# A change to a kernel

A Trainium2 kernel in raw Bass. Each change is traced through the code before it is run; then its result is given, and at the end why.

## The inputs

From the reference program:

~~~python
kernel_name = 'mk_metaformer_d1_conv_nchw256_r2_adef15'
~~~

The reference program's inputs, by name, type and shape:

~~~text
x: float32 [16, 128, 32, 32]
L0_conv_W_qkv: float32 [384, 128]
L0_conv_W_out: float32 [128, 128]
L0_conv_b_out: float32 [128]
L0_conv_g_norm: float32 [128]
L0_conv_g_out: float32 [128]
L0_ffn_gate_w: float32 [128, 8]
L0_ffn_gate_b: float32 [8]
L0_ffn_W1: float32 [8, 128, 256]
L0_ffn_b1: float32 [8, 256]
L0_ffn_W2: float32 [8, 256, 128]
L0_ffn_b2: float32 [8, 128]
~~~

## The kernel

This version passes the check below. Parts that the changes do not touch are left out, as marked.

~~~python
from contextlib import ExitStack
import concourse.bass as bass
from concourse import mybir
ALU = mybir.AluOpType
ACT = mybir.ActivationFunctionType
X_AXIS = mybir.AxisListType.X
F32 = mybir.dt.float32
BF16 = mybir.dt.bfloat16
I32 = mybir.dt.int32
P = 128
BATCH, CH, TOK = 16, 128, 1024
TILES = TOK // P
HALF = TOK // 2
HT = HALF // P
HEADS, HEAD_DIM = 4, 32
EXPERTS, HIDDEN = 8, 256
KT = HIDDEN // P
LN_C_EPS, LN_T_EPS, RMS_EPS = 1e-6, 1e-5, 1e-12
GROUPS = (2,) * 8
MAX_GROUP = max(GROUPS)
FIRST = tuple(sum(GROUPS[:g]) for g in range(len(GROUPS)))
ROWS = 256
SUB = ROWS // P
BLOCKS = tuple(2 * TOK * size // ROWS + EXPERTS - 1 for size in GROUPS)
BLOCK0 = tuple(sum(BLOCKS[:g]) for g in range(len(GROUPS)))
MAX_BLOCKS, ALL_BLOCKS = max(BLOCKS), sum(BLOCKS)
MOST = MAX_GROUP * TOK // ROWS
CAP = MAX_GROUP * TOK + ROWS
REGION = EXPERTS * CAP + (EXPERTS - 1) * ROWS
WROW = 2 * HIDDEN + KT + CH + 2
B1_COL, B2_COL = 2 * HIDDEN, 2 * HIDDEN + KT
QKV = 3 * P + 2
RING = 6
VALUES = 4
X1_RING, XF_RING, BACK_RING, YG_RING, OUT_RING = 8, 2, 3, 16, 4
PERIOD = 32
PE_SLOT = {"X0": 0, "X1": 2, "Q0": 10, "Q1": 11, "Q2": 12, "Q3": 13, "Q4": 14, "Q5": 15, "Q6": 16, "Q7": 17,
           "KT": 23.5, "KB": 26.5, "C": 33, "T0": 34.5, "T1": 36.5, "CT": 37, "M": 40.5, "F0": 45, "F1": 46.5,
           "G0": 66, "G1": 68, "L": 72, "count": 84}
BANK_OF = {"X0": 2, "X1": 2, "Q0": 2, "Q1": 3, "Q2": 2, "Q3": 3, "Q4": 2, "Q5": 3, "Q6": 2, "Q7": 3, "KT": 0, "KB": 0,
           "C": 3, "T0": 1, "T1": 3, "CT": 0, "M": 0, "F0": 0, "F1": 1, "G0": 0, "G1": 2, "L": 1, "count": 2,
           "Y0": 3, "Y1": 1}
ACT_SLOT = {"x_tok0": 1, "x_tok1": 3, "qkv": 10.5, "exp_q": 26, "exp_k": 29.5, "q_ch0": 35.75, "q_ch1": 37.75,
            "ctx_t": 39, "square0": 45.75, "square1": 47.25, "xf_ch0": 67.25, "xf_ch1": 69.25, "exp": 76.5}
DVE_SLOT = {"bn1_0": 2.5, "bn1_1": 4.5, "stats1": 6, "k_part": 20, "q_max": 22, "q_shift": 23, "k_max": 25,
            "k_shift": 28, "q_sum": 28.25, "q_norm": 31, "ctx": 35, "mix": 42.5, "ss0": 47, "ss1": 48.5,
            "norm0": 52, "norm1": 54, "x1": 56, "bn2_0": 57.5, "bn2_1": 59, "stats2": 61, "xf0": 64, "xf1": 66,
            "scores": 74, "pick": 78.5, "place": 86, "table": 88}
POOL_SLOT = {"r1": 7.5, "rms": 50, "r2": 62, "send": 90}
LOAD_X = -10
UP, DOWN = 3.75, 7.5
BLOCK_AFTER, FETCH_AFTER, ADD = 112, 10, 5
def group_of(n):
    return max(g for g in range(len(GROUPS)) if FIRST[g] <= n)
def group_of_block(q):
    return max(g for g in range(len(GROUPS)) if BLOCK0[g] <= q)
def start_slot(g):
    ready = PERIOD * (FIRST[g] + GROUPS[g] - 1) + BLOCK_AFTER
    return ready if g == 0 else max(ready, start_slot(g - 1) + PERIOD * GROUPS[g - 1])
def block_slot(q):
    g = group_of_block(q)
    return start_slot(g) + 4 * PERIOD * GROUPS[g] * (q - BLOCK0[g]) // BLOCKS[g] / 4
def fetch_slot(n, t):
    g = group_of(n)
    done = start_slot(g) + PERIOD * GROUPS[g] + FETCH_AFTER
    turn = PERIOD * -(-(done - FETCH_AFTER) // PERIOD) + FETCH_AFTER
    return turn + PERIOD * (n - FIRST[g]) + 2 * t
def join_slot(n, h):
    return fetch_slot(n, (h + 1) * HT - 1) + ADD + 1
BLOCK_SLOT = [block_slot(q) for q in range(ALL_BLOCKS)]
FETCH_SLOT = [[fetch_slot(n, t) for t in range(TILES)] for n in range(BATCH)]
JOIN_SLOT = [[join_slot(n, h) for h in range(2)] for n in range(BATCH)]
END = max(FETCH_SLOT[BATCH - 1]) + 30
def bank_order():
    uses = [(PERIOD * n + PE_SLOT[name], n, name) for n in range(BATCH) for name in PE_SLOT if name in BANK_OF]
    uses += [(JOIN_SLOT[n][h], n, f"Y{h}") for n in range(BATCH) for h in range(2)]
    return sorted(uses)
def wait(eng, sem, value):
    if value > 0:
        eng.wait_ge(sem, value)
def uses_before(q, r):
    return (q - r + RING - 1) // RING
def build(nc, x, w_qkv, w_out, b_out, g_norm, g_out, gate_w, gate_b, w1, b1, w2, b2, out):
    x_dram = x.rearrange("b c h w -> (b c) (h w)")
    out_dram = out.rearrange("b c h w -> (b c) (h w)")
    rows_in = [nc.dram_tensor(f"rows_in{i}", [REGION, CH], F32, kind="Internal").ap() for i in range(2)]
    rows_out = [nc.dram_tensor(f"rows_out{i}", [MAX_BLOCKS * ROWS, CH], F32, kind="Internal").ap() for i in range(2)]
    experts = nc.dram_tensor("experts", [EXPERTS * P, WROW], F32, kind="Internal").ap()
    with ExitStack() as ctx:
        def sb(name, shape, dt=F32):
            return ctx.enter_context(nc.sbuf_tensor(name, shape, dt))
        def sem(name):
            return ctx.enter_context(nc.semaphore(name))
        ab = ctx.enter_context(nc.psum_tensor("ab", [P, 4, HALF], F32))
        h_ps = ctx.enter_context(nc.psum_tensor("h_ps", [P, 2, HALF], F32))
        t_ps = ctx.enter_context(nc.psum_tensor("t_ps", [P, HALF], F32))
        y_ps = ctx.enter_context(nc.psum_tensor("y_ps", [P, HALF], F32))
        ident = sb("ident", [P, P])
        ones = sb("ones", [P, P])
        ones_bf = sb("ones_bf", [P, P], BF16)
        before_bf = sb("before_bf", [P, P], BF16)
        zeros = sb("zeros", [P, ROWS * CH // P])
        head_mask = sb("head_mask", [P, P])
        minus_half = sb("minus_half", [P, TILES])
        rms_eps = sb("rms_eps", [P, TILES])
        rank = sb("rank", [P, EXPERTS])
        region_i = sb("region_i", [P, EXPERTS], I32)
        region = sb("region", [P, EXPERTS])
        full_i = sb("full_i", [P, MOST], I32)
        full = sb("full", [P, MOST])
        upto_i = sb("upto_i", [P, EXPERTS, EXPERTS], I32)
        upto = sb("upto", [P, EXPERTS, EXPERTS])
        block_i = sb("block_i", [P, MAX_BLOCKS], I32)
        block_no = sb("block_no", [P, MAX_BLOCKS])
        block_row = sb("block_row", [P, MAX_BLOCKS])
        g_norm_bc = sb("g_norm_bc", [P, P])
        g_out_bc = sb("g_out_bc", [P, P])
        b_out_bc = sb("b_out_bc", [P, P])
        gate_b_bc = sb("gate_b_bc", [P, EXPERTS])
        gate_w_sb = sb("gate_w_sb", [P, EXPERTS])
        w_mean = sb("w_mean", [P, 3])
        wqkv_raw = sb("wqkv_raw", [P, 3, P])
        wqkv_c = sb("wqkv_c", [P, 3, P])
        w_out_raw = sb("w_out_raw", [P, P])
        b1_raw = sb("b1_raw", [EXPERTS * KT, P])
        b1_t = sb("b1_t", [P, EXPERTS * KT])
        wqkv_t = sb("wqkv_t", [P, 3 * P])
        w_out_t = sb("w_out_t", [P, P])
        x_sb = sb("x_sb", [P, 2, TOK])
        x_tok = sb("x_tok", [P, 2, TILES, CH])
        bn1 = sb("bn1", [P, TILES, 6])
        st1 = sb("st1", [P, 5, TILES])
        r1 = sb("r1", [P, TILES])
        qkv = sb("qkv", [P, TILES, QKV])
        q_stat = sb("q_stat", [P, 3, TILES * HEADS])
        k_part = sb("k_part", [P, P])
        k_max = sb("k_max", [P, 1])
        k_diag = sb("k_diag", [P, P])
        k_recip = sb("k_recip", [P, 1])
        ctx_d = sb("ctx_d", [P, P])
        ctx_t = sb("ctx_t", [P, P])
        mix = sb("mix", [P, 2, P])
        q_ch = sb("q_ch", [P, 2, TOK])
        square = sb("square", [P, 2, HALF])
        ss = sb("ss", [P, 2, TILES])
        r_rms = sb("r_rms", [P, TILES])
        x1_tok = sb("x1_tok", [P, X1_RING, TILES, CH])
        bn2 = sb("bn2", [P, TILES, 6])
        st2 = sb("st2", [P, 6, TILES])
        r2 = sb("r2", [P, TILES])
        xf_tok = sb("xf_tok", [P, XF_RING, TILES, CH])
        xf_ch = sb("xf_ch", [P, TOK])
        gate = sb("gate", [P, 6, TILES, EXPERTS])
        gate_stat = sb("gate_stat", [P, 6, TILES])
        pick = sb("pick", [P, MAX_GROUP, 2, TILES, EXPERTS])
        picked = sb("picked", [P, TILES + 1, EXPERTS], BF16)
        place = sb("place", [P, TILES, EXPERTS])
        placed = sb("placed", [P, 2, TILES, EXPERTS])
        start_row = sb("start_row", [P, 2, EXPERTS])
        share = sb("share", [P, X1_RING, 2, TILES])
        row_of = sb("row_of", [P, X1_RING, 2, TILES], I32)
        row_back = sb("row_back", [P, BACK_RING, MAX_GROUP, 2, TILES], I32)
        row_f = sb("row_f", [P, MAX_GROUP, 2, TILES])
        tab = sb("tab", [P, 6, EXPERTS])
        tab_m = sb("tab_m", [P, EXPERTS, MOST])
        tab_e = sb("tab_e", [P, EXPERTS, EXPERTS])
        tab_b = sb("tab_b", [P, 2, MAX_BLOCKS, EXPERTS])
        tab_s = sb("tab_s", [P, 2, MAX_BLOCKS])
        moved = sb("moved", [P, MAX_GROUP, 2, TILES, EXPERTS])
        moved_by = sb("moved_by", [P, MAX_GROUP, 2, TILES])
        plan = sb("plan", [P, 2, 2 * MAX_BLOCKS + EXPERTS], I32)
        xb = sb("xb", [P, RING, SUB, CH])
        wb = sb("wb", [P, RING, WROW])
        xt = sb("xt", [P, 2, ROWS])
        hid = sb("hid", [P, 2, KT, ROWS])
        yb = sb("yb", [P, RING, SUB, CH])
        y_rows = sb("y_rows", [P, YG_RING, 2, CH])
        out_sb = sb("out_sb", [P, OUT_RING, HALF])
        s_load_qkv, s_load_small, s_experts = sem("load_qkv"), sem("load_small"), sem("experts_in_dram")
        s_spare = sem("spare_rows_zeroed")
        s_const, s_ident, s_before = sem("const_done"), sem("ident_done"), sem("before_done")
        s_index = sem("index_consts")
        s_wqkv, s_wtr, s_wready = sem("wqkv_centered"), sem("weights_transposed"), sem("weights_ready")
        s_x_in = [sem("x_in0"), sem("x_in1")]
        s_x_tr, s_x_tok = sem("x_transposed"), sem("x_tok_done")
        s_st1, s_r1 = sem("stats1_step"), sem("r1_done")
        s_qkv_mm, s_qkv = sem("qkv_product"), sem("qkv_scaled")
        s_q_max, s_k_part = sem("q_max"), sem("k_part_max")
        s_q_sub, s_k_sub = sem("q_shifted"), sem("k_shifted")
        s_kt_mm, s_k_max, s_kb_mm = sem("k_max_transposed"), sem("k_max_step"), sem("k_max_spread")
        s_exp_q, s_exp_k = sem("exp_q_done"), sem("exp_k_done")
        s_q_sum, s_q_norm = sem("q_sum_step"), sem("q_normalised")
        s_c_mm, s_ctx = sem("context"), sem("context_step")
        s_ct_mm, s_ctx_t = sem("context_transposed"), sem("context_t_done")
        s_m_mm, s_mix = sem("mix_product"), sem("mix_done")
# ... lines 196 to 210 left out
        s_stored = [sem(f"block_stored{r}") for r in range(RING)]
        s_fetched = [sem(f"rows_fetched{r}") for r in range(YG_RING)]
        s_half, s_added = sem("first_share_added"), sem("both_shares_added")
        s_join, s_out_sb = sem("out_transposed"), sem("out_half_done")
        s_out = [sem(f"out_stored{r}") for r in range(OUT_RING)]
        ST1, ST2, GATE, PLACE, PLAN = 5, 7, 16, 5, 17
        WREADY = 4
        POOL_CONSTS = 6 + EXPERTS
        READ_OUT = {"F0": (s_y, 2, 1), "F1": (s_y, 2, 2), "X0": (s_x_tok, 2, 1), "X1": (s_x_tok, 2, 2),
# ... lines 220 to 226 left out
        for i, (_, n, name) in enumerate(order):
            last_read[n, name] = None, 0
            for _, m, other in reversed(order[:i]):
                if BANK_OF[other] == BANK_OF[name]:
                    s, per, k = READ_OUT[other]
                    last_read[n, name] = s, m * per + k
                    break
        def all_stored(eng, blocks):
            for r in range(RING):
                eng.wait_ge(s_stored[r], 16 * uses_before(blocks, r))
        def ticks():
            first = int(LOAD_X * 4)
            for tick in range(first, int(END * 4)):
                yield tick / 4
        block = ctx.enter_context(nc.Block())
        @block.sync
        def _(sp):
            def load_x(n):
                wait(sp, s_qkv_mm, (n - 1) * TILES)
                sp.dma_start(x_sb[:, n % 2, :], x_dram[n * P:(n + 1) * P, :]).then_inc(s_x_in[n % 2], 16)
            def values(at, count, top):
                _, got = nc.values_load_multi_w_load_instructions(
                    at, engines=[mybir.EngineType.SP], min_val=0, max_val=top,
                    skip_runtime_bounds_check_because="rows and experts are counted on the chip and clamped there")
                return got
            def zero_tails(p):
                sp.wait_ge(s_plan, PLAN * (p + 1))
                wait(sp, s_bt, BLOCK0[p - 1] if p > 0 else 0)
                first = 2 * MAX_BLOCKS
                for row in values(plan[0:1, p % 2, first:first + EXPERTS], EXPERTS, EXPERTS * CAP - ROWS):
                    sp.dma_start(rows_in[p % 2][bass.ds(row, ROWS), :].rearrange("(p s) c -> p (s c)", s=SUB),
                                 zeros[:, :]).then_inc(s_zeroed, 16)
            def load_block(q, rows):
                p = group_of_block(q)
                j, r = q - BLOCK0[p], q % RING
                if j == 0:
                    for n in range(FIRST[p], FIRST[p] + GROUPS[p]):
                        sp.wait_ge(s_sent[n % 4], 256 * (n // 4 + 1))
                    sp.wait_ge(s_zeroed, 16 * EXPERTS * (p + 1))
                if q == 0:
                    sp.wait_ge(s_experts, 16 * 5)
                    sp.wait_ge(s_spare, 16 * 2 * (EXPERTS - 1))
                if j % VALUES == 0:
                    some = min(VALUES, BLOCKS[p] - j)
                    rows[0] = values(plan[0:1, p % 2, j:j + some], some, REGION - ROWS)
                    rows[1] = values(plan[0:1, p % 2, MAX_BLOCKS + j:MAX_BLOCKS + j + some], some, (EXPERTS - 1) * P)
                wait(sp, s_bt, q - RING + 1)
                sp.dma_start(xb[:, r, :, :].rearrange("p s c -> p (s c)"),
                             rows_in[p % 2][bass.ds(rows[0][j % VALUES], ROWS), :].rearrange("(p s) c -> p (s c)", s=SUB)
                             ).then_inc(s_xb[r], 16)
                wait(sp, s_yb, q - RING + 1)
                sp.dma_start(wb[:, r, 0:B2_COL + CH],
                             experts[bass.ds(rows[1][j % VALUES], P), 0:B2_COL + CH]).then_inc(s_wb[r], 16)
            def store_block(q):
                p = group_of_block(q)
                j, r = q - BLOCK0[p], q % RING
                if j == 0 and p > 0:
                    wait(sp, s_added, TILES * FIRST[p - 1])
                sp.wait_ge(s_yb, q + 1)
                sp.dma_start(rows_out[p % 2][j * ROWS:(j + 1) * ROWS, :].rearrange("(p s) c -> p (s c)", s=SUB),
                             yb[:, r, :, :].rearrange("p s c -> p (s c)")).then_inc(s_stored[r], 16)
            def store_out(n, h):
                half = 2 * n + h
                sp.wait_ge(s_out_sb, half + 1)
                sp.dma_start(out_dram[n * P:(n + 1) * P, h * HALF:(h + 1) * HALF],
                             out_sb[:, half % OUT_RING, :]).then_inc(s_out[half % OUT_RING], 16)
            def load_experts():
                for k in range(KT):
                    sp.dma_start(wide[:, :, HIDDEN + k * CH:HIDDEN + (k + 1) * CH],
                                 w2[:, k * P:(k + 1) * P, :]).then_inc(s_experts, 16)
                sp.dma_start(wide[:, :, 0:HIDDEN], w1).then_inc(s_experts, 16)
                sp.dma_start(wide[:, :, B2_COL:B2_COL + CH],
                             b2.unsqueeze(1).broadcast_to((EXPERTS, P, CH))).then_inc(s_experts, 16)
                sp.wait_ge(s_wready, WREADY)
                sp.dma_start(wide[:, :, B1_COL:B2_COL].rearrange("e p k -> p e k"),
                             b1_t[:, :].rearrange("p (e k) -> p e k", k=KT)).then_inc(s_experts, 16)
                sp.wait_ge(s_const, POOL_CONSTS)
                for i in range(2):
                    for j in range(EXPERTS - 1):
                        spare = rows_in[i][EXPERTS * CAP + j * ROWS:EXPERTS * CAP + (j + 1) * ROWS, :]
                        sp.dma_start(spare.rearrange("(p s) c -> p (s c)", s=SUB), zeros[:, :]).then_inc(s_spare, 16)
            wide = experts.rearrange("(e p) w -> e p w", p=P)
            load_x(0)
            sp.dma_start(wqkv_raw[:, :, :], w_qkv.rearrange("(j o) c -> o j c", j=3)).then_inc(s_load_qkv, 16)
            sp.dma_start(g_norm_bc[:, :], g_norm.partition_broadcast(P)).then_inc(s_load_qkv, 16)
            load_x(1)
            load_experts()
            rows = {}
            for g in ticks():
                for n in range(2, BATCH):
                    if g == PERIOD * n + LOAD_X:
                        load_x(n)
                for p in range(len(GROUPS)):
                    if g == PERIOD * (FIRST[p] + GROUPS[p] - 1) + DVE_SLOT["table"] + 3:
                        zero_tails(p)
                for q in range(ALL_BLOCKS):
                    if g == BLOCK_SLOT[q] - 4:
                        load_block(q, rows)
                    if g == BLOCK_SLOT[q] + DOWN + 3:
                        store_block(q)
                for n in range(BATCH):
                    for h in range(2):
                        if g == JOIN_SLOT[n][h] + 2.5:
                            store_out(n, h)
            for r in range(OUT_RING):
                sp.wait_ge(s_out[r], 16 * (2 * BATCH // OUT_RING))
        @block.gpsimd
        def _(pool):
            pool.memset(ident[:, :], 0.0).then_inc(s_ident, 1)
            pool.memset(ones[:, :], 1.0).then_inc(s_const, 1)
            pool.memset(minus_half[:, :], -0.5).then_inc(s_const, 1)
            pool.memset(rms_eps[:, :], RMS_EPS).then_inc(s_const, 1)
            pool.memset(ones_bf[:, :], 1.0).then_inc(s_const, 1)
            pool.memset(zeros[:, :], 0.0).then_inc(s_const, 1)
            pool.memset(qkv[:, :, 3 * P:QKV], 1.0).then_inc(s_const, 1)
            for e in range(EXPERTS):
                pool.memset(rank[:, e:e + 1], float(EXPERTS - e)).then_inc(s_const, 1)
            pool.memset(before_bf[:, :], 1.0).then_inc(s_before, 1)
            pool.wait_ge(s_ident, 1)
            pool.affine_select(out=ident[:, :], in_=ident[:, :], compare_op=ALU.not_equal, fill=1.0,
                               base=0, pattern=[[-1, P]], channel_multiplier=1).then_inc(s_ident, 1)
            pool.wait_ge(s_before, 1)
            pool.affine_select(out=before_bf[:, :], in_=before_bf[:, :], compare_op=ALU.is_gt, fill=0.0,
                               base=0, pattern=[[1, P]], channel_multiplier=-1).then_inc(s_before, 1)
            pool.iota(region_i[:, :], pattern=[[CAP, EXPERTS]], base=0, channel_multiplier=0).then_inc(s_index, 1)
            pool.iota(full_i[:, :], pattern=[[ROWS, MOST]], base=0, channel_multiplier=0).then_inc(s_index, 1)
            pool.iota(upto_i[:, :, :], pattern=[[1, EXPERTS], [-1, EXPERTS]], base=0,
                      channel_multiplier=0).then_inc(s_index, 1)
            pool.iota(block_i[:, :], pattern=[[1, MAX_BLOCKS]], base=0, channel_multiplier=0).then_inc(s_index, 1)
            def power(n, s):
                if s == POOL_SLOT["r1"]:
                    wait(pool, s_qkv, n * TILES)
                    pool.wait_ge(s_st1, n * ST1 + ST1)
                    pool.tensor_tensor(r1[:, :], st1[:, 4, :], minus_half[:, :], ALU.pow).then_inc(s_r1, 1)
                if s == POOL_SLOT["rms"]:
                    wait(pool, s_y, n * 2)
                    pool.wait_ge(s_ss, n * 2 + 2)
                    pool.tensor_tensor(ss[:, 1, :], ss[:, 0, :], rms_eps[:, :], ALU.add).then_inc(s_rms, 1)
                    pool.wait_ge(s_rms, n * 2 + 1)
                    pool.tensor_tensor(r_rms[:, :], ss[:, 1, :], minus_half[:, :], ALU.pow).then_inc(s_rms, 1)
                if s == POOL_SLOT["r2"]:
                    wait(pool, s_xf, n * 2)
                    pool.wait_ge(s_st2, n * ST2 + ST2)
                    pool.tensor_tensor(r2[:, :], st2[:, 3, :], minus_half[:, :], ALU.pow).then_inc(s_r2, 1)
            def send(n, i):
                t, k = i // 2, i % 2
                if i == 0:
                    pool.wait_ge(s_xf, n * 2 + 2)
                    pool.wait_ge(s_place, PLACE * (n + 1))
                    g = group_of(n)
                    wait(pool, s_bt, BLOCK0[g - 1] if g > 0 else 0)
                pool.indirect_dma_start(
                    out=rows_in[group_of(n) % 2],
                    out_offset=bass.IndirectOffsetOnAxis(ap=row_of[:, n % X1_RING, k, t:t + 1], axis=0),
                    in_=xf_tok[:, n % XF_RING, t, :], in_offset=None).then_inc(s_sent[n % 4], 16)
            def fetch(n, i):
                t, k, p = i // 2, i % 2, group_of(n)
                r = (n * TILES + t) % YG_RING
                if i == 0:
                    pool.wait_ge(s_back, p + 1)
                    all_stored(pool, BLOCK0[p] + BLOCKS[p])
                if k == 0:
                    wait(pool, s_added, n * TILES + t + 1 - YG_RING)
                pool.indirect_dma_start(
                    out=y_rows[:, r, k, :], out_offset=None, in_=rows_out[p % 2],
                    in_offset=bass.IndirectOffsetOnAxis(
                        ap=row_back[:, p % BACK_RING, n - FIRST[p], k, t:t + 1], axis=0)
                ).then_inc(s_fetched[r], 16)
            pool.wait_ge(s_const, POOL_CONSTS)
            for g in ticks():
                for n in range(BATCH):
                    power(n, g - PERIOD * n)
                    for i in range(2 * TILES):
                        if g == PERIOD * n + POOL_SLOT["send"] + i:
                            send(n, i)
                        if g == FETCH_SLOT[n][0] + i:
                            fetch(n, i)
        @block.scalar
        def _(act):
            act.dma_start(w_out_raw[:, :], w_out).then_inc(s_load_small, 16)
            act.dma_start(g_out_bc[:, :], g_out.partition_broadcast(P)).then_inc(s_load_small, 16)
            act.dma_start(b_out_bc[:, :], b_out.partition_broadcast(P)).then_inc(s_load_small, 16)
            act.dma_start(gate_b_bc[:, :], gate_b.partition_broadcast(P)).then_inc(s_load_small, 16)
            act.dma_start(gate_w_sb[:, :], gate_w).then_inc(s_load_small, 16)
            act.dma_start(b1_raw[:, :], b1.rearrange("e (k p) -> (e k) p", p=P)).then_inc(s_load_small, 16)
            def attention(n, s):
                for h in [h for h in range(2) if s == ACT_SLOT[f"x_tok{h}"]]:
                    if h == 0:
                        wait(act, s_x1, n - 1)
                    act.wait_ge(s_x_tr, n * 2 + h + 1)
                    act.activation(x_tok[:, n % 2, h * HT:(h + 1) * HT, :].rearrange("p t c -> p (t c)"),
                                   ab[:, BANK_OF[f"X{h}"], :], ACT.Copy).then_inc(s_x_tok, 1)
                for t in [t for t in range(TILES) if s == ACT_SLOT["qkv"] + t]:
                    if t == 0:
                        act.wait_ge(s_r1, n + 1)
                        act.wait_ge(s_const, POOL_CONSTS)
                        wait(act, s_c_mm, n)
                        wait(act, s_q_tr, n * 2)
                    act.wait_ge(s_qkv_mm, n * TILES + t + 1)
                    act.activation(qkv[:, t, 0:3 * P], ab[:, BANK_OF[f"Q{t}"], 0:3 * P], ACT.Copy,
                                   scale=r1[:, t:t + 1]).then_inc(s_qkv, 1)
                if s == ACT_SLOT["exp_q"]:
                    act.wait_ge(s_q_sub, n + 1)
                    act.activation(qkv[:, :, 0:P], qkv[:, :, 0:P], ACT.Exp).then_inc(s_exp_q, 1)
                if s == ACT_SLOT["exp_k"]:
                    act.wait_ge(s_k_sub, n + 1)
                    act.activation(qkv[:, :, P:2 * P], qkv[:, :, P:2 * P], ACT.Exp).then_inc(s_exp_k, 1)
                for h in [h for h in range(2) if s == ACT_SLOT[f"q_ch{h}"]]:
                    act.wait_ge(s_q_tr, n * 2 + h + 1)
                    if h == 0:
                        wait(act, s_fin, (n - 1) * 2)
                    act.activation(q_ch[:, n % 2, h * HALF:(h + 1) * HALF], ab[:, BANK_OF[f"T{h}"], :],
                                   ACT.Copy).then_inc(s_q_ch, 1)
                if s == ACT_SLOT["ctx_t"]:
                    act.wait_ge(s_ct_mm, n + 1)
                    wait(act, s_m_mm, n)
                    act.activation(ctx_t[:, :], ab[:, BANK_OF["CT"], 0:P], ACT.Copy).then_inc(s_ctx_t, 1)
                for h in [h for h in range(2) if s == ACT_SLOT[f"square{h}"]]:
                    wait(act, s_ss, (n - 1) * 2 + h + 1)
                    act.wait_ge(s_fin, n * 2 + h + 1)
                    act.activation(square[:, h, :], ab[:, BANK_OF[f"F{h}"], :], ACT.Square).then_inc(s_square, 1)
                for h in [h for h in range(2) if s == ACT_SLOT[f"xf_ch{h}"]]:
                    act.wait_ge(s_g_tr, n * 2 + h + 1)
                    if h == 0:
                        wait(act, s_lg_mm, n)
                    act.activation(xf_ch[:, h * HALF:(h + 1) * HALF], ab[:, BANK_OF[f"G{h}"], :],
                                   ACT.Copy).then_inc(s_xf_ch, 1)
                if s == ACT_SLOT["exp"]:
                    act.wait_ge(s_gate, n * GATE + 3)
                    act.activation(gate[:, 2, :, :], gate[:, 1, :, :], ACT.Exp).then_inc(s_gate_exp, 1)
            def take_xt(q):
                act.wait_ge(s_bt, q + 1)
                wait(act, s_up, q - 1)
                act.activation(xt[:, q % 2, :], t_ps[:, 0:ROWS], ACT.Copy).then_inc(s_xt, 1)
            def gelu(q, k):
                act.wait_ge(s_up, q + 1)
                if k == 0:
                    wait(act, s_down, q - 1)
                act.activation(hid[:, q % 2, k, :], h_ps[:, q % 2, k * ROWS:(k + 1) * ROWS], ACT.Gelu,
                               bias=wb[:, q % RING, B1_COL + k:B1_COL + k + 1]).then_inc(s_gelu, 1)
            def take_out(n, h):
                half = 2 * n + h
                r = half % OUT_RING
                act.wait_ge(s_join, half + 1)
                wait(act, s_out[r], 16 * (half // OUT_RING))
                act.activation(out_sb[:, r, :], ab[:, BANK_OF[f"Y{h}"], :], ACT.Copy).then_inc(s_out_sb, 1)
            for g in ticks():
                for n in range(BATCH):
                    attention(n, g - PERIOD * n)
                for q in range(ALL_BLOCKS):
                    if g == BLOCK_SLOT[q] + 0.75:
                        take_xt(q)
                    for k in range(KT):
                        if g == BLOCK_SLOT[q] + UP + 1.25 + 0.5 * k:
                            gelu(q, k)
                for n in range(BATCH):
                    for h in range(2):
                        if g == JOIN_SLOT[n][h] + 1:
                            take_out(n, h)
        @block.vector
        def _(dve):
            def then(ins, sem, value):
                ins.then_inc(sem, 1)
                dve.wait_ge(sem, value)
            for i in range(HEADS):
                rows = slice(i * HEAD_DIM, (i + 1) * HEAD_DIM)
                for j in range(HEADS):
                    dve.memset(head_mask[rows, j * HEAD_DIM:(j + 1) * HEAD_DIM],
                               float(HEAD_DIM) ** -0.5 if i == j else 0.0).then_inc(s_index, 1)
            dve.memset(picked[:, TILES, :], 0.0).then_inc(s_index, 1)
            consts = 4 + HEADS * HEADS + 1
            dve.wait_ge(s_const, POOL_CONSTS)
            dve.wait_ge(s_ident, 2)
            dve.wait_ge(s_load_qkv, 32)
            then(dve.tensor_tensor(wqkv_c[:, :, :], wqkv_raw[:, :, :],
                                   g_norm_bc[:, :].unsqueeze(1).broadcast_to((P, 3, P)), ALU.mult), s_wqkv, 1)
            then(dve.tensor_reduce(w_mean[:, :], wqkv_c[:, :, :], X_AXIS, ALU.add), s_wqkv, 2)
            then(dve.tensor_scalar(w_mean[:, :], w_mean[:, :], 1.0 / CH, None, ALU.mult), s_wqkv, 3)
            for j in range(3):
                dve.tensor_scalar(wqkv_raw[:, j, :], wqkv_c[:, j, :], w_mean[:, j:j + 1], None,
                                  ALU.subtract).then_inc(s_wqkv, 1)
            dve.wait_ge(s_wtr, 1)
            dve.tensor_copy(wqkv_t[:, :], h_ps[:, 0, 0:3 * P]).then_inc(s_wqkv, 1)
            dve.wait_ge(s_load_small, 16 * 6)
            dve.tensor_scalar(g_out_bc[:, :], g_out_bc[:, :], float(CH) ** 0.5, None, ALU.mult).then_inc(s_wready, 1)
            dve.tensor_scalar(b_out_bc[:, :], b_out_bc[:, :], 1.0 / HEADS, None, ALU.mult).then_inc(s_wready, 1)
            dve.wait_ge(s_wtr, 2)
            dve.tensor_copy(w_out_t[:, :], h_ps[:, 1, 0:P]).then_inc(s_wready, 1)
            dve.tensor_copy(b1_t[:, :], h_ps[:, 1, P:P + EXPERTS * KT]).then_inc(s_wready, 1)
            dve.wait_ge(s_index, consts)
            dve.tensor_copy(region[:, :], region_i[:, :]).then_inc(s_index, 1)
            dve.tensor_copy(full[:, :], full_i[:, :]).then_inc(s_index, 1)
            dve.tensor_scalar(upto[:, :, :], upto_i[:, :, :], 0.0, None, ALU.is_ge).then_inc(s_index, 1)
            dve.tensor_copy(block_no[:, :], block_i[:, :]).then_inc(s_index, 1)
            dve.tensor_scalar(block_row[:, :], block_i[:, :], float(ROWS), None, ALU.mult).then_inc(s_index, 1)
            dve.wait_ge(s_index, consts + 5)
            dve.wait_ge(s_wready, WREADY)
            def per_head(k):
                return q_stat[:, k, :].rearrange("p (t h) -> p t h", h=HEADS)
            def over_dims(k):
                return per_head(k).unsqueeze(3).broadcast_to((P, TILES, HEADS, HEAD_DIM))
            q_heads = qkv[:, :, 0:P].rearrange("p t (h d) -> p t h d", d=HEAD_DIM)
            def attention(n, s):
                for h in [h for h in range(2) if s == DVE_SLOT[f"bn1_{h}"]]:
                    dve.wait_ge(s_x_tok, n * 2 + h + 1)
                    if h == 0:
                        wait(dve, s_r1, n)
                    for t in range(h * HT, (h + 1) * HT):
                        last = dve.bn_stats(bn1[:, t, :], x_tok[:, n % 2, t, :])
                    if h == 1:
                        last.then_inc(s_st1, 1)
                if s == DVE_SLOT["stats1"]:
                    dve.wait_ge(s_st1, n * ST1 + 1)
                    stats1(n * ST1)
                if s == DVE_SLOT["k_part"]:
                    dve.wait_ge(s_qkv, (n + 1) * TILES)
                    wait(dve, s_kt_mm, n)
                    dve.tensor_reduce(k_part[:, :], qkv[:, :, P:2 * P].rearrange("p t c -> p c t"),
                                      X_AXIS, ALU.max).then_inc(s_k_part, 1)
                if s == DVE_SLOT["q_max"]:
                    dve.tensor_reduce(per_head(0), q_heads, X_AXIS, ALU.max).then_inc(s_q_max, 1)
                if s == DVE_SLOT["q_shift"]:
                    dve.wait_ge(s_q_max, n + 1)
                    dve.tensor_tensor(q_heads, q_heads, over_dims(0), ALU.subtract).then_inc(s_q_sub, 1)
                if s == DVE_SLOT["k_max"]:
                    dve.wait_ge(s_kt_mm, n + 1)
                    then(dve.tensor_reduce(k_max[:, :], ab[:, BANK_OF["KT"], 0:P], X_AXIS, ALU.max), s_k_max, n * 2 + 1)
                    wait(dve, s_kb_mm, n)
                    dve.tensor_scalar(k_diag[:, :], ident[:, :], k_max[:, 0:1], None, ALU.mult).then_inc(s_k_max, 1)
                if s == DVE_SLOT["k_shift"]:
                    dve.wait_ge(s_kb_mm, n + 1)
# ... lines 558 to 586 left out
                for h in [h for h in range(2) if s == DVE_SLOT[f"norm{h}"]]:
                    if h == 0:
                        dve.wait_ge(s_rms, n * 2 + 2)
                        wait(dve, s_join, (n - X1_RING + 1) * 2)
                    bank = ab[:, BANK_OF[f"F{h}"], :]
                    for k in range(HT):
                        t = h * HT + k
                        last = dve.scalar_tensor_tensor(
                            out=x1_tok[:, n % X1_RING, t, :], in0=bank[:, k * P:(k + 1) * P],
                            scalar=r_rms[:, t:t + 1], in1=g_out_bc[:, :], op0=ALU.mult, op1=ALU.mult)
                    last.then_inc(s_y, 1)
                x1 = x1_tok[:, n % X1_RING, :, :]
                if s == DVE_SLOT["x1"]:
                    dve.wait_ge(s_y, n * 2 + 2)
# ... lines 601 to 612 left out
                for h in [h for h in range(2) if s == DVE_SLOT[f"xf{h}"]]:
                    if h == 0:
                        dve.wait_ge(s_r2, n + 1)
                        wait(dve, s_g_tr, (n - XF_RING + 1) * 2)
                        if n >= XF_RING:
                            dve.wait_ge(s_sent[(n - XF_RING) % 4], 256 * ((n - XF_RING) // 4 + 1))
                    for t in range(h * HT, (h + 1) * HT):
                        last = dve.tensor_scalar(xf_tok[:, n % XF_RING, t, :], x1[:, t, :], st2[:, 5, t:t + 1],
                                                 r2[:, t:t + 1], ALU.subtract, ALU.mult)
                    last.then_inc(s_xf, 1)
# ... lines 623 to 630 left out
            def stats1(base):
                mean_e, m2_e, mean_o, m2_o = (bn1[:, :, k] for k in (1, 2, 4, 5))
                dve.tensor_tensor(st1[:, 0, :], mean_e, mean_o, ALU.subtract)
                then(dve.tensor_tensor(st1[:, 1, :], m2_e, m2_o, ALU.add), s_st1, base + 2)
                dve.tensor_scalar(st1[:, 3, :], st1[:, 1, :], 1.0 / CH, RMS_EPS * LN_C_EPS / CH, ALU.mult, ALU.add)
                then(dve.scalar_tensor_tensor(out=st1[:, 2, :], in0=st1[:, 0, :], scalar=0.25, in1=st1[:, 0, :],
                                              op0=ALU.mult, op1=ALU.mult), s_st1, base + 3)
                then(dve.tensor_tensor(st1[:, 2, :], st1[:, 2, :], st1[:, 3, :], ALU.add), s_st1, base + 4)
                dve.tensor_scalar(st1[:, 4, :], st1[:, 2, :], 1.0 + RMS_EPS / CH, None, ALU.mult).then_inc(s_st1, 1)
            def stats2(base):
                mean_e, m2_e, mean_o, m2_o = (bn2[:, :, k] for k in (1, 2, 4, 5))
                then(dve.tensor_tensor(st2[:, 0, :], mean_e, mean_o, ALU.subtract), s_st2, base + 2)
                then(dve.tensor_tensor(st2[:, 4, :], mean_e, mean_o, ALU.add), s_st2, base + 3)
                then(dve.tensor_tensor(st2[:, 1, :], m2_e, m2_o, ALU.add), s_st2, base + 4)
                dve.tensor_scalar(st2[:, 5, :], st2[:, 4, :], 0.5, None, ALU.mult)
                dve.tensor_scalar(st2[:, 1, :], st2[:, 1, :], 1.0 / CH, LN_T_EPS, ALU.mult, ALU.add).then_inc(s_st2, 1)
                then(dve.scalar_tensor_tensor(out=st2[:, 2, :], in0=st2[:, 0, :], scalar=0.25, in1=st2[:, 0, :],
                                              op0=ALU.mult, op1=ALU.mult), s_st2, base + 6)
                dve.tensor_tensor(st2[:, 3, :], st2[:, 1, :], st2[:, 2, :], ALU.add).then_inc(s_st2, 1)
# ... lines 650 to 652 left out
            def over_experts(stat):
                return stat.unsqueeze(2).broadcast_to((P, TILES, EXPERTS))
# ... lines 655 to 667 left out
            def choose(n):
                base, r, i = n * GATE, n % X1_RING, n - FIRST[group_of(n)]
                first_of, second_of = pick[:, i, 0, :, :], pick[:, i, 1, :, :]
                dve.wait_ge(s_gate_exp, n + 1)
                wait(dve, s_added, (n - X1_RING + 1) * TILES)
                dve.tensor_reduce(total, exps, X_AXIS, ALU.add).then_inc(s_gate, 1)
                then(dve.scalar_tensor_tensor(out=rest, in0=first_of, scalar=-2.0, in1=exps, op0=ALU.mult,
# ... lines 675 to 684 left out
            def find_rows(n):
# ... lines 686 to 696 left out
                then(dve.tensor_reduce(row_f[:, i, :, :], placed[:, :, :, :], X_AXIS, ALU.add), s_place, base + 4)
                dve.tensor_copy(row_of[:, n % X1_RING, :, :], row_f[:, i, :, :]).then_inc(s_place, 1)
            def make_plan(p):
                size, blocks, last = GROUPS[p], BLOCKS[p], FIRST[p] + GROUPS[p] - 1
                base, ends = p * PLAN, start_row[:, last % 2, :]
                counts, blocks_of, upto_sum, gap, shift = (tab[:, i, :] for i in range(5))
# ... lines 703 to 712 left out
                then(dve.tensor_reduce(blocks_of, tab_m[:, :, :], X_AXIS, ALU.add), s_plan, base + 4)
                dve.tensor_scalar(gap, blocks_of, -float(ROWS), float(CAP), ALU.mult, ALU.add).then_inc(s_plan, 1)
                then(dve.tensor_tensor(tab_e[:, :, :], upto[:, :, :],
                                       blocks_of.unsqueeze(1).broadcast_to((P, EXPERTS, EXPERTS)), ALU.mult),
# ... lines 717 to 729 left out
                then(dve.tensor_tensor(shift, upto_sum, blocks_of, ALU.subtract), s_plan, base + 14)
                then(dve.scalar_tensor_tensor(out=shift, in0=shift, scalar=float(ROWS), in1=region[:, :], op0=ALU.mult,
                                              op1=ALU.subtract), s_plan, base + 15)
                flat = "p i k t e -> p (i k t) e"
# ... lines 734 to 738 left out
                dve.wait_ge(s_plan, base + PLAN)
                wait(dve, s_added, FIRST[p - BACK_RING + 1] * TILES if p >= BACK_RING else 0)
                dve.tensor_tensor(row_back[:, p % BACK_RING, 0:size, :, :].rearrange("p i k t -> p (i k t)"),
                                  moved_by[:, 0:size, :, :].rearrange("p i k t -> p (i k t)"),
                                  row_f[:, 0:size, :, :].rearrange("p i k t -> p (i k t)"), ALU.add).then_inc(s_back, 1)
            def take_y(q):
                dve.wait_ge(s_down, q + 1)
                wait(dve, s_stored[q % RING], 16 * (q // RING))
                dve.tensor_tensor(yb[:, q % RING, :, :], y_ps[:, 0:ROWS].rearrange("p (s c) -> p s c", c=CH),
                                  wb[:, q % RING, B2_COL:B2_COL + CH].unsqueeze(1).broadcast_to((P, SUB, CH)),
                                  ALU.add).then_inc(s_yb, 1)
            def add_rows(n, t):
                k = n * TILES + t
                r, acc = k % YG_RING, x1_tok[:, n % X1_RING, t, :]
                dve.wait_ge(s_fetched[r], 32 * (k // YG_RING + 1))
                then(dve.scalar_tensor_tensor(out=acc, in0=y_rows[:, r, 0, :], scalar=share[:, n % X1_RING, 0, t:t + 1],
                                              in1=acc, op0=ALU.mult, op1=ALU.add), s_half, k + 1)
                dve.scalar_tensor_tensor(out=acc, in0=y_rows[:, r, 1, :], scalar=share[:, n % X1_RING, 1, t:t + 1],
                                         in1=acc, op0=ALU.mult, op1=ALU.add).then_inc(s_added, 1)
            for g in ticks():
# ... lines 759 to 768 left out
        def _(pe):
            def claim(n, name):
                s, count = last_read[n, name]
                if s is not None:
                    wait(pe, s, count)
                return ab[:, BANK_OF[name], :]
            def turn(n, name, src, done):
                bank = claim(n, name)
                for k in range(HT):
                    last = pe.transpose(bank[:, k * P:(k + 1) * P], src(k), ident[:, :])
                last.then_inc(done, 1)
            def attention(n, s):
# ... lines 781 to 825 left out
                for h in [h for h in range(2) if s == PE_SLOT[f"G{h}"]]:
                    pe.wait_ge(s_xf, n * 2 + h + 1)
                    turn(n, f"G{h}", lambda k: xf_tok[:, n % XF_RING, h * HT + k, :], s_g_tr)
                if s == PE_SLOT["L"]:
                    pe.wait_ge(s_xf_ch, n * 2 + 2)
# ... lines 831 to 849 left out
            def turn_block(q):
                r = q % RING
                pe.wait_ge(s_xb[r], 16 * (q // RING + 1))
                wait(pe, s_xt, q)
                for i in range(SUB):
                    last = pe.transpose(t_ps[:, i * P:(i + 1) * P], xb[:, r, i, :], ident[:, :])
                last.then_inc(s_bt, 1)
            def up(q):
                r = q % RING
                pe.wait_ge(s_wb[r], 16 * (q // RING + 1))
                pe.wait_ge(s_xt, q + 1)
                wait(pe, s_gelu, (q - 1) * KT)
                for k in range(KT):
                    last = pe.matmul(h_ps[:, q % 2, k * ROWS:(k + 1) * ROWS], wb[:, r, k * P:(k + 1) * P],
                                     xt[:, q % 2, :], start=True, stop=True)
                last.then_inc(s_up, 1)
            def down(q):
                r = q % RING
                pe.wait_ge(s_gelu, (q + 1) * KT)
                wait(pe, s_yb, q)
                for i in range(SUB):
                    for k in range(KT):
                        last = pe.matmul(y_ps[:, i * P:(i + 1) * P], hid[:, q % 2, k, i * P:(i + 1) * P],
                                         wb[:, r, HIDDEN + k * CH:HIDDEN + (k + 1) * CH], start=k == 0,
                                         stop=k == KT - 1)
                last.then_inc(s_down, 1)
            def join(n, h):
                pe.wait_ge(s_added, n * TILES + (h + 1) * HT)
                turn(n, f"Y{h}", lambda k: x1_tok[:, n % X1_RING, h * HT + k, :], s_join)
            def prepare_weights():
                pe.wait_ge(s_wqkv, 6)
                pe.wait_ge(s_ident, 2)
                pe.wait_ge(s_const, POOL_CONSTS)
                for j in range(3):
                    last = pe.transpose(h_ps[:, 0, j * P:(j + 1) * P], wqkv_raw[:, j, :], ident[:, :])
                last.then_inc(s_wtr, 1)
                pe.wait_ge(s_load_small, 16 * 6)
                pe.transpose(h_ps[:, 1, 0:P], w_out_raw[:, :], ident[:, :])
                n_b1 = EXPERTS * KT
                pe.transpose(h_ps[:, 1, P:P + n_b1], b1_raw[:, :], ident[0:n_b1, 0:n_b1]).then_inc(s_wtr, 1)
# ... lines 890 to 904 left out
_INS = ['x', 'L0_conv_W_qkv', 'L0_conv_W_out', 'L0_conv_b_out', 'L0_conv_g_norm', 'L0_conv_g_out',
        'L0_ffn_gate_w', 'L0_ffn_gate_b', 'L0_ffn_W1', 'L0_ffn_b1', 'L0_ffn_W2', 'L0_ffn_b2']
_OUTS = [((16, 128, 32, 32), 'float32')]
def kernel(**inputs):
# ... lines 909 to 914 left out
    for name in _INS:
        a = _np.ascontiguousarray(inputs[name])
        arrays[f"in_{name}_dram"] = a
        args.append(nc.dram_tensor(f"in_{name}_dram", a.shape, _mybir.dt.from_np(a.dtype), kind="ExternalInput").ap())
    for i, (shape, dtype) in enumerate(_OUTS):
        dt = _mybir.dt.from_np(_np.dtype(dtype))
        args.append(nc.dram_tensor(f"out_{i}_dram", shape, dt, kind="ExternalOutput").ap())
# ... lines 922 to 926 left out
~~~

## The check

Each version is built for the chip and then run in the instruction-level simulator with its race detector on. The run must end, and the outputs must be finite and agree with the reference within bounds. A version can fail by a data race, a semaphore race, a deadlock, NaN or inf, wrong values, a read of memory that it has not written, or a refusal by the build. The simulator fills memory that was never written with NaN and refuses most reads of bytes that still belong to an earlier tile. The race detector takes semaphore waits and drains, with what follows from them, as order. Queue order serves between TensorE's matmuls and transposes, except in the row-tile case below; on another engine it does not order a compute instruction's write after an earlier compute instruction's read, whatever the distance. It also counts as data races, when nothing orders them, two engines on one PSUM bank and 32-partition quadrant, reads included; two matmuls from different row tiles of one tiling mode into one bank and quadrant; and two Pool instructions in which different Q7 cores both read or both write the same 16 partitions, the cores being counted from each operand's start partition. A wait on an engine's compute instruction covers its earlier compute instructions. Most reads of SBUF or PSUM bytes last written under another tensor's name are refused, padding included.

## Change 1, to the kernel above

~~~diff
--- before.py
+++ after.py
@@ -16,7 +16,7 @@
 EXPERTS, HIDDEN = 8, 256
 KT = HIDDEN // P
 LN_C_EPS, LN_T_EPS, RMS_EPS = 1e-6, 1e-5, 1e-12
-GROUPS = (2,) * 8
+GROUPS = (2, 4, 4, 4, 2)
 MAX_GROUP = max(GROUPS)
 FIRST = tuple(sum(GROUPS[:g]) for g in range(len(GROUPS)))
 ROWS = 256
@@ -32,7 +32,7 @@
 QKV = 3 * P + 2
 RING = 6
 VALUES = 4
-X1_RING, XF_RING, BACK_RING, YG_RING, OUT_RING = 8, 2, 3, 16, 4
+X1_RING, XF_RING, BACK_RING, YG_RING, OUT_RING = 12, 2, 3, 16, 4
 PERIOD = 32
 PE_SLOT = {"X0": 0, "X1": 2, "Q0": 10, "Q1": 11, "Q2": 12, "Q3": 13, "Q4": 14, "Q5": 15, "Q6": 16, "Q7": 17,
            "KT": 23.5, "KB": 26.5, "C": 33, "T0": 34.5, "T1": 36.5, "CT": 37, "M": 40.5, "F0": 45, "F1": 46.5,
~~~

### Trace

1. Diff in order.
 - Hunk 1: `GROUPS` becomes (2, 4, 4, 4, 2). Derived: `MAX_GROUP` 4, `FIRST` (0, 2, 6, 10, 14), `BLOCKS` (23, 39, 39, 39, 23), `MOST` 16, `CAP` 4352, `REGION` 36608. It touches `pick`, `row_f`, `moved`, `tab_m`, `tab_b`, `plan`, `row_back`, the DRAM row buffers and every slot function.
 - Hunk 2: `X1_RING` 8 to 12. It touches `x1_tok`, `share`, `row_of` and the waits indexed by it.

2. Space. `x1_tok` becomes 12*8*128*4 = 49152 bytes. Other large tensors: `y_rows` 16384, `wb` 6*644*4 = 15456, `qkv` 12352, and `x_sb`, `x_tok`, `q_ch`, `xf_tok`, `out_sb` 8192 each. Adding all the printed `sb` lines gives about 191500 bytes per partition. The Trainium skill's SBUF page gives about 208 KiB usable, which is 212992. PSUM is unchanged. Space closes.

3. Does the ring of 12 reuse `x1_tok` too early? norm for n=12 waits `s_join` >= (12-11)*2 = 2, so image 0 is transposed out. n=15 waits for 8, which covers images 0 to 3. Nominally image 3 joins near slot 480 and norm(15) stands at 532. `row_of` and `share` use the same modulus. Closed by `wait(dve, s_join, (n - X1_RING + 1) * 2)`.

4. Region capacity. A group of four has 4096 tokens, and an expert gets at most 4096 rows, below `CAP` 4352. A send for group 2 waits `s_bt` >= `BLOCK0[1]` = 23, so all of group 0 has been read before `rows_in[0]` is rewritten. Order holds.

5. Start slots by hand. g=0: 32*1+112 = 144. g=1: max(272, 208) = 272. g=2: max(400, 400) = 400. g=3: max(528, 528) = 528. g=4: ready is 32*15+112 = 592, but 528+128 = 656 wins.

6. Does the store for group 3 stall for ever? `store_block` at 528+10.5 = 538.5 waits `s_added` >= 8*6 = 48. Image 5's last add stands near 541. Its fetches are issued at 522 to 537 on Pool and wait on group 1's stored blocks, which SP has already issued. SP stalls briefly, with nothing those adds need behind it. A delay only.

7. Fetch slots by hand. g=0: turn 234, so images 0 and 1 at 234, 266. g=1: turn 426, images 2 to 5 at 426, 458, 490, 522. g=2: 554 to 650. g=3: done = 528+128+10 = 666, and 656/32 = 20.5 rounds to 21, so turn = 672+10 = 682; images 10 to 13 stand at 682, 714, 746, 778. g=4: done = 656+64+10 = 730, and 720/32 = 22.5 rounds to 23, so turn = 746; images 14 and 15 stand at 746, 778. Image 14 shares image 12's slots and image 15 shares image 13's.

8. Does the overlap only interleave harmlessly? Pool's loop at g=746 visits n=12 first and emits `fetch(12, 0)` (t=0, k=0), then `fetch(14, 0)`. `fetch(12, 1)`, the second share of the same tile, comes only at g=747. `fetch(14, 0)` has k == 0 and executes `wait(pool, s_added, n * TILES + t + 1 - YG_RING)`, which is 112+0+1-16 = 97.

9. Who can raise `s_added` to 97? Images 0 to 11 give 96. The 97th must come from tile (12, 0) or a later one. `add_rows(12, 0)` has k=96, r=0, and waits `s_fetched[0]` >= 32*(6+1) = 224. Slot 0 has 6*32 = 192 from earlier uses, and `fetch(12, 0)` brings 208. The missing 16 are `fetch(12, 1)`, behind the blocked wait on Pool's queue. No other tile past 95 has had both shares fetched: image 13 starts at 778, and image 14 is the blocked one. The cycle is Pool waits on DVE, DVE waits on Pool.

10. DVE's tick loop lines are left out, but the cycle does not depend on them: any `add_rows` beyond 96 needs a pair of fetches that Pool has not issued. Even past that point, `add_rows(14, 0)` would ask `s_half` >= 113 with image 13 unadded.

11. Other places: `row_back` at p=3 waits `s_added` >= 16, which covers group 0, and p=4 waits for 48, which covers group 1. Both are reached before the stall.

12. Weighing: space, ring reuse and region size close. The Pool wait at `fetch(14, 0)` cannot be met on any schedule, and no race or bad read was found ahead of it. The forecast is that the run stops making progress in the last fetches and is reported as a deadlock.

Verdict before the run: it deadlocks (chance of passing: 3 in 100).

### Result

The version deadlocked.

~~~text
DeadlockException: Deadlock detected!
simulate(): machine quiescent with 17 timeline(s) still parked — deadlock:
  core 0 I-10972: parked on SemWait { wait: SyncWait { sync_type: semaphore, id: 185, ant_name: Some("rows_fetched0"), wait_mode: sem_ge_imm, wait_value: Some(224), wait_reg: None }, receive_overhead_ns: 7 }
  core 0 I-15406: parked on SemWait { wait: SyncWait { sync_type: semaphore, id: 202, ant_name: Some("both_shares_added"), wait_mode: sem_ge_imm, wait_value: Some(100), wait_reg: None }, receive_overhead_ns: 12 }
  core 0 I-3479: parked on SemWait { wait: SyncWait { sync_type: semaphore, id: 204, ant_name: Some("out_half_done"), wait_mode: sem_ge_imm, wait_value: Some(25), wait_reg: None }, receive_overhead_ns: 0 }
[cut]
~~~

## Trying a fix

Steps 7 to 9 found it: `rows_fetched0` at 224 is the wait of `add_rows(12, 0)`, starved by `fetch(14, 0)` ahead of `fetch(12, 1)`. The waits for `both_shares_added` 100 and `out_half_done` 25 are `join(12, 0)` and `store_out(12, 0)`. A repair can keep each group's fetch turn behind the previous group's images.

~~~diff
--- before.py
+++ after.py
@@ -61,9 +61,11 @@
     g = group_of_block(q)
     return start_slot(g) + 4 * PERIOD * GROUPS[g] * (q - BLOCK0[g]) // BLOCKS[g] / 4
+def fetch_turn(g):
+    done = start_slot(g) + PERIOD * GROUPS[g] + FETCH_AFTER
+    turn = PERIOD * -(-(done - FETCH_AFTER) // PERIOD) + FETCH_AFTER
+    return turn if g == 0 else max(turn, fetch_turn(g - 1) + PERIOD * GROUPS[g - 1])
 def fetch_slot(n, t):
     g = group_of(n)
-    done = start_slot(g) + PERIOD * GROUPS[g] + FETCH_AFTER
-    turn = PERIOD * -(-(done - FETCH_AFTER) // PERIOD) + FETCH_AFTER
-    return turn + PERIOD * (n - FIRST[g]) + 2 * t
+    return fetch_turn(g) + PERIOD * (n - FIRST[g]) + 2 * t
 def join_slot(n, h):
     return fetch_slot(n, (h + 1) * HT - 1) + ADD + 1
~~~

The turns become 234, 426, 554, 682 and 810; only the last moves, from 746. Images 14 and 15 then fetch at 810 and 842, after image 13's 778 to 793, so `s_added` and `s_half` count in image order. The phase stays 10 modulo 32, and `JOIN_SLOT` and `END` follow. No memory is added. The store waits for 48 and 80 shares only delay SP. A left-out guard on `plan` or a hidden race is the remaining risk, judged small. Chance of passing: 88 in 100.

The patched version passed the check.

The run confirms the new turns in the simulator; it was not run on a chip. The patch cures the fault and keeps the groups and `X1_RING`. It gives up the planned overlap of the last two groups' fetches; a later `start_slot` for group 4 would separate the turns too. That `s_half` counts in image order rests on the left-out tick loop. The "48 and 80 shares" are tiles with both shares added.

## Why change 1 failed

`s_added` is one count over tiles, meant to rise in image order. So the wait in `fetch` for tile `n * TILES + t` can be met only if both fetches of every tile up to `n * TILES + t - YG_RING` stand before it on Pool. `fetch_slot` rounded each group's end up to a turn with no term for the turn before. In the kernel before the change the turns are 234+64g, with two images of 32 each, so no two overlap.

By the code, a chip would hang as well (not run): the cycle is in waits and queue order.

The trace in hindsight. The forecast was right, and steps 7 to 9 decided it; their slots and counts hold when recounted. The SBUF total of step 2 recounts to 191520 bytes. Step 10 touches the left-out DVE tick loop, but its cycle does not depend on it. The result settles the doubt of step 6: the stop is at image 12, past the store stall of group 3. The patched version, which changes only the fetch turns, passed with the new groups and the ring of 12.

To carry over. When group sizes change in a kernel whose queue order comes from computed slots, compute every group's turn. Where two overlap, check that no work a ring wait counts stands behind that wait, and that a count taken in image order still rises in that order.
